# A change to a kernel

A Trainium2 kernel in raw Bass. Each change is traced through the code before it is run; then its result is given, and at the end why.

## The inputs

From the reference program:

~~~python
kernel_name = 'mk_recurrent_d2_jaxref_r8_6c4351'
~~~

The reference program's inputs, by name, type and shape:

~~~text
L0_attn_x: float32 [16, 512, 128]
L0_attn_x_proj_w: float32 [64, 128]
L0_attn_dt_proj_w: float32 [128, 32]
L0_attn_dt_proj_b: float32 [128]
L0_attn_A_log: float32 [128, 16]
L0_attn_D: float32 [128]
L0_attn_x_proj_b_w: float32 [64, 128]
L0_attn_dt_proj_b_w: float32 [128, 32]
L0_attn_dt_proj_b_b: float32 [128]
L0_attn_A_b_log: float32 [128, 16]
L0_attn_D_b: float32 [128]
L0_ffn_router_w: float32 [128, 8]
L0_ffn_w1: float32 [128, 512]
L0_ffn_b1: float32 [512]
L0_ffn_w2: float32 [512, 128]
L0_ffn_b2: float32 [128]
L1_attn_W_in: float32 [384, 128]
L1_attn_W_zxbcdt: float32 [772, 128]
L1_attn_conv_w: float32 [512, 4]
L1_attn_conv_b: float32 [512]
L1_attn_dt_bias: float32 [4]
L1_attn_A_log: float32 [4]
L1_attn_D_param: float32 [4]
L1_attn_norm_pre_w: float32 [128]
L1_attn_norm_gated_w: float32 [256]
L1_attn_W_out: float32 [128, 256]
L1_ffn_wqkv: float32 [2, 128, 1536]
L1_ffn_q_scale: float32 [2, 64]
L1_ffn_k_scale: float32 [2, 64]
L1_ffn_wo: float32 [2, 512, 128]
L1_ffn_ln_g: float32 [2, 128]
L1_ffn_ln_b: float32 [2, 128]
L1_ffn_w1: float32 [2, 128, 682]
L1_ffn_b1: float32 [2, 682]
L1_ffn_w2: float32 [2, 341, 128]
L1_ffn_b2: float32 [2, 128]
~~~

## The kernel

This version passes the check below. Parts that the changes do not touch are left out, as marked.

~~~python
from contextlib import ExitStack
import numpy as np
import concourse.bass as bass
from concourse import mybir
F32 = mybir.dt.float32
BF16 = mybir.dt.bfloat16
I32 = mybir.dt.int32
ALU = mybir.AluOpType
ACT = mybir.ActivationFunctionType
AX = mybir.AxisListType
NB, T, D = 16, 512, 128
P = 128
NT = T // P
# ... lines 14 to 16 left out
HM, PM, DI = 4, 64, 256
TAPS = 4
HA, DH, INNER = 8, 64, 512
# ... lines 20 to 34 left out
TABLES = ("cosq", "sinq", "cosk", "sink")
# ... lines 36 to 43 left out
A_JOBS = ([("xT", "a_xT", 1), ("mean", "a_xn", 1), ("var", "a_ln", 1), ("dlow", "a_dlow", 1),
           ("bc0", "a_bcr", 1), ("bc1", "a_bcr", 2), ("z0", "a_zrel", 1), ("z1", "a_zrel", 2), ("router", "a_rd", 1)]
          + [(f"up{m}", "a_h1", m + 1) for m in range(4)] + [("rbc", "a_rbc", 1)]
# ... lines 47 to 56 stand in the diff
UNITS = [(half, g) for half in range(2) for g in range(HA // 2)]
NU = len(UNITS)
UNIT = 4
LAG_T, LAG_V = 2, 3
UNITS_END = UNIT + NU + LAG_V
for _l in range(NL):
    for _s in range(UNITS_END):
        _n = _s - UNIT
        if _s < NT:
            B_JOBS += [(f"q{_l}{_s}", "t_sin", 8 * _l + 2 * _s + 1), (f"k{_l}{_s}", "t_sin", 8 * _l + 2 * _s + 2)]
            B_JOBS += [(f"v{_l}{_w}", "t_v", 7 * _l + _w) for _w in (2 * _s + 1, 2 * _s + 2) if _w < NW]
        if 2 <= _s < 2 + NT:
            B_JOBS += [(f"qt{_l}{_s - 2}", "t_q", 8 * _l + 2 * _s - 2), (f"kt{_l}{_s - 2}", "t_k", 4 * _l + _s - 1)]
        if 0 <= _n < NU:
            B_JOBS += [(f"S{_l}_{_n}", "t_sub", NU * _l + _n + 1)]
        if LAG_T <= _n < NU + LAG_T:
            B_JOBS += [(f"PT{_l}_{_n - LAG_T}", "t_PT", NU * _l + _n - LAG_T + 1)]
    B_JOBS += [(f"wo{_l}", "f_xa", _l + 1), (f"lmean{_l}", "f_xr", _l + 1), (f"lvar{_l}", "f_ln", _l + 1)]
# ... lines 75 to 93 stand in the diff
            return a0 + (slot - b0) * (a1 - a0) // (b1 - b0)
PER = dict(load=16, store=16, a_mid=2, a_bch=2, a_bcr=2, a_zabs=2, a_zrel=2, a_top=4, a_h1=4, a_down=4,
           a_dA=2 * NS, a_Cs=2 * NS, a_bx=2 * NS, a_h=2 * NS, a_hc=2 * NS, a_yacc=2 * NS,
           m_xs=4, m_sz=2, m_ea=3, m_ld=4, m_L=4, m_M=4, m_Ce=3, m_xdt=2, m_sttmp=2, m_st=3, m_y2=2, m_y3=2,
           m_ysq=2, t_xs=2 * NL, f_xs=2 * NL, t_v=7 * NL, t_k=4 * NL, t_r=4 * NL, t_rln=4 * NL, t_clip=4 * NL, t_oT=4 * NL,
# ... lines 99 to 104 left out
def build(nc, x, wpack, cpack, mask, tables, taps, rowpack, out):
    ctx = ExitStack()
    with ctx:
# ... lines 108 to 110 left out
        def sem(name):
            if name not in sems:
                sems[name] = ctx.enter_context(nc.semaphore(name))
            return sems[name]
        def step(name, i, k=None):
            per = PER.get(name, 1)
            return sem(name), i * per + (per if k is None else k)
        def later(i):
            return not isinstance(i, int) or i > 0
        def before(name, i, k=None):
            per = PER.get(name, 1)
            return sem(name), i * per + ((per if k is None else k) - per)
        banks = [ctx.enter_context(nc.psum_tensor(f"bank{b}", [P, 512], F32)) for b in range(8)]
        y_acc, o_acc = banks[2], banks[7]
# ... lines 125 to 130 left out
        def bank(ring, job):
            return place(ring, job)[0]
# ... lines 133 to 138 left out
        def used(ring, job, i):
            return later(i) or not reader(ring, job)[1]
        def vacant(ring, job, i):
            (_, name, k), earlier = reader(ring, job)
            return before(name, i, k) if earlier else step(name, i, k)
        def full(ring, job):
            return sem(f"{ring}bank{place(ring, job)[1]}_full")
        def filled(ring, job, i):
            _, b, k, per = place(ring, job)
            return sem(f"{ring}bank{b}_full"), i * per + k + 1
# ... lines 149 to 153 left out
        def c(name, a=0, b=None, rows=slice(0, P)):
            at, n = COFF[name]
            return C[rows, at + a:at + (n if b is None else b)]
        ident = c("ident")
# ... lines 158 to 168 left out
        wz_f, wdt_f = w("mwz"), w("mwdt")
        wout_f = w("wout").rearrange("p (g n) -> p g n", g=2)
        wc_f = sb("wc_f", [TAPS, 512])
# ... lines 172 to 192 left out
        xn2 = sb("xn2", [T])
        rsB = sb("rsB", [T])
        xs0 = sb("xs0", [T + 1])
        hpad = sb("hpad", [T + 3])
# ... lines 197 to 218 left out
        vt = sb("vt", [NW - 1, INNER])
        Pm = sb("Pm", [3, T])
# ... lines 221 to 225 left out
        sq = Pm
        xsA, x2, xo = xs0, x1b, xa
        gl, ha = on, kT
        big1 = kT[:, :, :].rearrange("p q (h l) -> p q h l", h=HM)
        big2 = oT[:, :, :].rearrange("p q (h l) -> p q h l", h=HM)
        xbc, sz, y3 = vt[:, 0:4], vt[:, 4:6], PT
# ... lines 232 to 238 stand in the diff
        dtb_row = rows_b[:, 0:16]
        alog_row = rows_b[:, 16:32]
        def over(ap, n):
            return ap.unsqueeze(2).to_broadcast([ap.shape[0], ap.shape[1], n])
        def each(ap, n):
            return ap.unsqueeze(1).to_broadcast([ap.shape[0], n, ap.shape[1]])
        def wait_alone(e, name, i, k=None):
            per = PER.get(name, 1)
            value = i * per + (per if k is None else k)
            if not isinstance(i, int):
                value = e.snap(value)
# ... lines 250 to 253 left out
        def share(stage):
            at = [next(stage)]
            def upto(slot):
                while at[0] <= slot:
                    at[0] = next(stage, DONE)
# ... lines 259 to 264 stand in the diff
        def alone(stage):
            share(stage)(DONE - 1)
# ... lines 267 to 279 stand in the diff
            sp.dma_start(W[:, :], wpack).then_inc(sem("weights"), 16)
            sp.dma_start(C[:, :], cpack).then_inc(sem("consts"), 16)
            sp.dma_start(Pm[:, :, :].rearrange("p a b -> p (a b)")[:, 0:640], mask).then_inc(sem("mask"), 16)
            for l in range(NL):
                sp.dma_start(rot[:, l], tables).then_inc(sem("tables"), 16)
            sp.dma_start(tmp1[:, 0, :], rowpack[32:32 + T].partition_broadcast(P)).then_inc(sem("scales"), 16)
            sp.dma_start(wc_f[:, :, :], taps.partition_broadcast(P)).then_inc(sem("taps"), 16)
            sp.dma_start(rows_b[:, :], rowpack[0:32].partition_broadcast(P)).then_inc(sem("rows"), 16)
            def prologue(i):
                yield PRO
                if later(i):
                    sp.wait_ge(*before("a_xT", i))
                src = x_v[i] if isinstance(i, int) else x_v[bass.ds(i, 1)].rearrange("b p q d -> (b p) q d")
                sp.dma_start(x_tok[:, :, :], src).then_inc(sem("load"), 16)
            def scan(i):
# ... lines 295 to 306 stand in the diff
            mm = nc.tensor.matmul
            pe.wait_ge(sem("setup"), SETUP)
            def prologue(i):
                yield PRO
                pe.wait_ge(*step("load", i))
                if used("A", "xT", i):
                    pe.wait_ge(*vacant("A", "xT", i))
                b = bank("A", "xT")
                for q in range(NT):
                    last = nc.tensor.transpose(b[:, q * P:(q + 1) * P], x_tok[:, q, :], ident)
                last.then_inc(full("A", "xT"), 1)
                yield PRO + 1
                pe.wait_ge(*step("a_xT", i))
                if used("A", "mean", i):
                    pe.wait_ge(*vacant("A", "mean", i))
                b = bank("A", "mean")
                mm(b[:, :], centre[:, :], xT[:, :], start=True, stop=True).then_inc(full("A", "mean"), 1)
                yield PRO + 2
                pe.wait_ge(*step("a_xsq", i))
                if used("A", "var", i):
                    pe.wait_ge(*vacant("A", "var", i))
                b = bank("A", "var")
                mm(b[:, :], inv128[:, :], xsq[:, :], start=True, stop=True).then_inc(full("A", "var"), 1)
                yield PRO + 3
                pe.wait_ge(*step("a_xn", i))
                if used("A", "dlow", i):
                    pe.wait_ge(*vacant("A", "dlow", i))
                b = bank("A", "dlow")
                mm(b[0:64, :], w("wdelta"), xn[:, :], start=True, stop=True).then_inc(full("A", "dlow"), 1)
                for d in range(2):
                    if used("A", f"bc{d}", i):
                        pe.wait_ge(*vacant("A", f"bc{d}", i))
                    b = bank("A", f"bc{d}")
                    mm(b[0:96, :], w("wbc", 96 * d, 96 * d + 96), xn[:, :],
                       start=True, stop=True).then_inc(full("A", f"bc{d}"), 1)
                yield PRO + 4
                pe.wait_ge(*step("a_dlow", i))
                for d in range(2):
                    r = slice(RK * d, RK * d + RK)
                    if used("A", f"z{d}", i):
                        pe.wait_ge(*vacant("A", f"z{d}", i))
                    b = bank("A", f"z{d}")
                    mm(b[:, :], w("dtw", rows=r), dlow[r, :], start=True, stop=True).then_inc(full("A", f"z{d}"), 1)
                if used("A", "router", i):
                    pe.wait_ge(*vacant("A", "router", i))
# ... lines 352 to 354 left out
                last.then_inc(full("A", "router"), 1)
# ... lines 356 to 383 left out
            def scan(i):
                def accumulate(k):
                    pe.wait_ge(*step("a_hc", i, k + 1))
                    if k == 0:
                        pe.wait_ge(*step("a_fo", i))
                    mm(y_acc[:, :], ident, hc[:, k % 2, :], start=(k == 0), stop=(k == 2 * NS - 1))\
                        .then_inc(sem("a_yacc"), 1)
                yield SCAN
                pe.wait_ge(*step("a_parts", i))
                for k in range(2 * NS):
                    yield SCAN + k
                    d, s = k // NS, k % NS
                    for name, o in (("B", 0), ("C", NS)):
                        if used("A", f"{name}{k}", i):
                            pe.wait_ge(*vacant("A", f"{name}{k}", i))
                        b = bank("A", f"{name}{k}")
                        mm(b[:, :], sel16[0:96, o + s:o + s + 1].to_broadcast([96, P]), parts[0:96, d, :], start=True, stop=True)\
                            .then_inc(full("A", f"{name}{k}"), 1)
                    if k >= 2:
                        accumulate(k - 2)
                yield A_END
                accumulate(2 * NS - 2)
                accumulate(2 * NS - 1)
            def norm_sum(ring, job, i, weights, rhs):
                if used(ring, job, i):
                    pe.wait_ge(*vacant(ring, job, i))
                b = bank(ring, job)
                mm(b[:, :], weights, rhs, start=True, stop=True).then_inc(full(ring, job), 1)
            def head(i):
# ... lines 413 to 419 left out
                pe.wait_ge(*step("m_xn", i))
# ... lines 421 to 426 left out
                pe.wait_ge(*step("m_h", i))
                if used("A", "mdt", i):
                    pe.wait_ge(*vacant("A", "mdt", i))
# ... lines 430 to 433 left out
                last.then_inc(full("A", "mdt"), 1)
                yield HEAD + 6
                pe.wait_ge(*step("m_dta", i))
                if used("A", "acs", i):
                    pe.wait_ge(*vacant("A", "acs", i))
                b = bank("A", "acs")
                mm(b[:, 0:16], c("tri"), dta[:, :], start=True, stop=True).then_inc(full("A", "acs"), 1)
                yield HEAD + 7
                pe.wait_ge(*step("m_acs", i))
                if used("A", "acl", i):
# ... lines 444 to 464 stand in the diff
                        pe.wait_ge(*vacant("B", f"ab{q}", i))
                    b = bank("B", f"ab{q}")
                    for h in range(HM):
                        n = q * HM + h
# ... lines 469 to 475 stand in the diff
                b = bank("B", "G")
                for q in range(NT):
                    ts = slice(q * P, (q + 1) * P)
                    last = mm(b[:, ts], xbc[:, 2, ts], xbc[:, 3, ts], start=True, stop=True)
# ... lines 480 to 493 stand in the diff
                    if used("B", f"st{q}", i):
                        pe.wait_ge(*vacant("B", f"st{q}", i))
# ... lines 496 to 502 stand in the diff
                for g in range(2):
                    if used("B", f"y{g}", i):
                        pe.wait_ge(*vacant("B", f"y{g}", i))
                    b = bank("B", f"y{g}")
                    for q in range(NT):
                        for hh in range(2):
                            h = 2 * g + hh
                            dst = b[hh * PM:(hh + 1) * PM, q * P:(q + 1) * P]
                            last = mm(dst, xdt[:, q, h, :], big2[:, q, h, :], start=True, stop=(q == 0))
# ... lines 512 to 518 stand in the diff
                for g in range(2):
                    pe.wait_ge(*step("m_ysq", i, g + 1))
                    last = mm(b[:, :], inv256[:, :], tmp2[:, g, :], start=(g == 0), stop=(g == 1))
                last.then_inc(full("B", "yss"), 1)
                if used("B", "mo", i):
                    pe.wait_ge(*vacant("B", "mo", i))
                b = bank("B", "mo")
                for g in range(2):
                    last = mm(b[:, :], wout_f[:, g, :], y3[:, g, :], start=(g == 0), stop=(g == 1))
                last.then_inc(full("B", "mo"), 1)
                for l in range(NL):
# ... lines 530 to 532 left out
                    pe.wait_ge(*step("t_xs", i, 2 * l + 2))
# ... lines 534 to 539 left out
                    def channel_major(s):
                        for kind, name in enumerate(("qt", "kt")):
                            pe.wait_ge(*step("t_qk", i, 8 * l + 2 * s + kind + 1))
                            if used("B", f"{name}{l}{s}", i):
                                pe.wait_ge(*vacant("B", f"{name}{l}{s}", i))
# ... lines 545 to 548 left out
                            last.then_inc(full("B", f"{name}{l}{s}"), 1)
                    def scores(n):
# ... lines 551 to 554 left out
                        if used("B", f"S{l}_{n}", i):
                            pe.wait_ge(*vacant("B", f"S{l}_{n}", i))
# ... lines 557 to 564 left out
                        last.then_inc(full("B", f"S{l}_{n}"), 1)
                    def turn(n):
                        pe.wait_ge(*step("t_P", i, NU * l + n + 1))
                        if used("B", f"PT{l}_{n}", i):
                            pe.wait_ge(*vacant("B", f"PT{l}_{n}", i))
                        b = bank("B", f"PT{l}_{n}")
                        for wi in range(4):
                            last = nc.tensor.transpose(b[:, wi * P:(wi + 1) * P], Pm[:, n % 3, wi * P:(wi + 1) * P], ident)
                        last.then_inc(full("B", f"PT{l}_{n}"), 1)
                    def weigh(n):
# ... lines 575 to 577 left out
                            pe.wait_ge(*step("t_v", i, 7 * l + (3 if half == 0 else 7)))
                        if n % 2 == 0:
# ... lines 580 to 586 stand in the diff
                                h = 2 * g + hh
                                to = (n % 2) * 256 + wi * WIN
                                last = mm(o_acc[hh * DH:(hh + 1) * DH, to:to + WIN],
# ... lines 590 to 592 left out
                    for s in range(UNITS_END):
# ... lines 594 to 606 left out
                    pe.wait_ge(*step("t_oT", i, 4 * l + 4))
                    if used("B", f"wo{l}", i):
                        pe.wait_ge(*vacant("B", f"wo{l}", i))
# ... lines 610 to 612 left out
                    last.then_inc(full("B", f"wo{l}"), 1)
# ... lines 614 to 621 left out
                    for m, (at, n) in enumerate(HT):
                        for kind, o in (("fg", HID), ("fa", 0)):
                            if used("B", f"{kind}{l}{m}", i):
                                pe.wait_ge(*vacant("B", f"{kind}{l}{m}", i))
                            b = bank("B", f"{kind}{l}{m}")
                            mm(b[0:n, :], w(f"w1_{l}", o + at, o + at + n), tmp1[:, 1, :], start=True, stop=True)\
                                .then_inc(full("B", f"{kind}{l}{m}"), 1)
                    yield at_l + UNITS_END + 4
                    if used("B", f"fd{l}", i):
                        pe.wait_ge(*vacant("B", f"fd{l}", i))
                    b = bank("B", f"fd{l}")
                    for m, (at, n) in enumerate(HT):
                        pe.wait_ge(*step("f_ha", i, 3 * l + m + 1))
# ... lines 635 to 649 stand in the diff
            act.wait_ge(sem("weights"), 16)
            act.wait_ge(sem("rows"), 16)
            def tables():
                nc.scalar.preload_act_table_set("natural_log_exp_and_others")
            def shifted(dst, src, name, after, i, k):
                act.wait_ge(*step(after, i, k))
                nc.scalar.copy(dst[0:64, 0:T], src[0:64, :]).then_inc(sem(name), 1)
                nc.scalar.copy(dst[64:P, 1:T + 1], src[64:P, :]).then_inc(sem(name), 1)
            tables()
            f(neg_a[:, :], w("alog"), ACT.Exp).then_inc(sem("expA"), 1)
            f(neg_am[:, :], alog_row, ACT.Exp).then_inc(sem("expA"), 1)
            act.wait_ge(sem("setup"), SETUP)
            def prologue(i):
# ... lines 663 to 665 left out
                if later(i):
                    act.wait_ge(*before("a_x1", i))
                nc.scalar.copy(xT[:, :], b[:, :]).then_inc(sem("a_xT"), 1)
# ... lines 669 to 671 left out
                if later(i):
                    act.wait_ge(*before("m_h", i))
# ... lines 674 to 679 left out
                f(rstd[:, :], xsq[:, :], ACT.Exp, scale=-0.5).then_inc(sem("a_rstd"), 1)
# ... lines 681 to 683 left out
                nc.scalar.copy(dlow[0:64, :], b[0:64, :]).then_inc(sem("a_dlow"), 1)
                for d in range(2):
                    act.wait_ge(*filled("A", f"bc{d}", i))
                    b = bank("A", f"bc{d}")
                    nc.scalar.copy(parts[0:96, d, :], b[0:96, :]).then_inc(sem("a_bch"), 1)
# ... lines 689 to 696 left out
                f(ez[:, :, :], ez[:, :, :], ACT.Exp, scale=-1.0).then_inc(sem("a_ez"), 1)
# ... lines 698 to 700 left out
                f(rt[:, 1], rt[:, 0], ACT.Exp).then_inc(sem("a_re"), 1)
# ... lines 702 to 712 left out
                nc.scalar.copy(rbc[:, :], b[:, :]).then_inc(sem("a_rbc"), 1)
# ... lines 714 to 717 left out
            def scan(i):
                yield SCAN
                act.wait_ge(*step("a_delta", i))
                for k in range(2 * NS):
                    yield SCAN + k
                    if k >= 2:
                        act.wait_ge(*step("a_h", i, k - 1))
                    f(dA[:, k % 2, :], delta[:, k // NS, :], ACT.Exp, scale=neg_a[:, k:k + 1])\
                        .then_inc(sem("a_dA"), 1)
                    act.wait_ge(*filled("A", f"C{k}", i))
                    b = bank("A", f"C{k}")
                    if k >= 2:
                        act.wait_ge(*step("a_hc", i, k - 1))
                    nc.scalar.copy(Cs[:, k % 2, :], b[:, :]).then_inc(sem("a_Cs"), 1)
            def head(i):
                yield HEAD
                act.wait_ge(*filled("A", "hmean", i))
                b = bank("A", "hmean")
                f(xsq[:, :], b[:, :], ACT.Square).then_inc(sem("m_xsq"), 1)
                yield HEAD + 1
                act.wait_ge(*filled("A", "hvar", i))
                b = bank("A", "hvar")
                f(xsq[:, :], b[:, :], ACT.Ln, bias=col_eps[:, 0:1]).then_inc(sem("m_ln"), 1)
                act.wait_ge(*step("m_ln", i))
                f(xsq[:, :], xsq[:, :], ACT.Exp, scale=-0.5).then_inc(sem("m_r"), 1)
                yield HEAD + 2
                act.wait_ge(*step("m_q", i))
                f(xc[:, :], mq[:, :], ACT.Square).then_inc(sem("m_qsq"), 1)
                yield HEAD + 3
                act.wait_ge(*filled("A", "mss", i))
                b = bank("A", "mss")
                f(xsq[:, :], b[:, :], ACT.Ln, bias=col_eps[:, 0:1]).then_inc(sem("m_qln"), 1)
                act.wait_ge(*step("m_qln", i))
                f(xsq[:, :], xsq[:, :], ACT.Exp, scale=-0.5).then_inc(sem("m_qr"), 1)
                yield HEAD + 5
                act.wait_ge(*step("m_dtz", i))
                f(dtk[:, 1], dtk[:, 0], ACT.Abs).then_inc(sem("m_dabs"), 1)
                act.wait_ge(*step("m_dabs", i))
                f(dtk[:, 2], dtk[:, 1], ACT.Exp, scale=-1.0).then_inc(sem("m_dez"), 1)
                act.wait_ge(*step("m_dez", i))
                f(dtk[:, 3], dtk[:, 2], ACT.Ln, bias=col_one[:, 0:1]).then_inc(sem("m_dln"), 1)
                yield HEAD + 7
                act.wait_ge(*filled("A", "acl", i))
                b = bank("A", "acl")
# ... lines 762 to 775 stand in the diff
                for t in range(2):
                    act.wait_ge(*filled("B", f"mz{t}", i))
# ... lines 778 to 800 stand in the diff
                act.wait_ge(*step("m_yln", i))
                f(rsB[:, :], rsB[:, :], ACT.Exp, scale=-0.5).then_inc(sem("m_yr"), 1)
                for l in range(NL):
                    at_l = LAYER + l * LAYER_SLOTS
                    for s in range(UNITS_END):
                        yield at_l + s
                        n = s - UNIT
                        if s < NT:
# ... lines 809 to 814 left out
                            for at in (2 * s + 1, 2 * s + 2):
                                if at < NW:
                                    act.wait_ge(*filled("B", f"v{l}{at}", i))
                                    b = bank("B", f"v{l}{at}")
                                    nc.scalar.copy(vt[:, at - 1, :], b[:, :]).then_inc(sem("t_v"), 1)
# ... lines 820 to 822 left out
                            f(rqk[:, s], rqk[:, s], ACT.Exp, scale=-0.5).then_inc(sem("t_r"), 1)
# ... lines 824 to 835 left out
                        if LAG_T <= n < NU + LAG_T:
# ... lines 837 to 841 left out
                            nc.scalar.copy(PT[:, k % 2, :], b[:, :]).then_inc(sem("t_PT"), 1)
                        if 0 <= n < NU:
                            act.wait_ge(*step("t_sub", i, NU * l + n + 1))
                            f(Pm[:, n % 3, :], Pm[:, n % 3, :], ACT.Exp).then_inc(sem("t_exp"), 1)
                        if LAG_V <= n < NU + LAG_V and (n - LAG_V) % 2 == 1:
# ... lines 847 to 849 left out
                            nc.scalar.copy(oT[:, g - 1:g + 1, half * 256:(half + 1) * 256],
                                           o_acc[:, :].rearrange("p (g t) -> p g t", g=2)).then_inc(sem("t_oT"), 1)
# ... lines 852 to 862 left out
                    f(rsB[:, :], rsB[:, :], ACT.Exp, scale=-0.5).then_inc(sem("f_r"), 1)
# ... lines 864 to 871 left out
                    tables()
                    yield at_l + UNITS_END + 4
                    if l + 1 < NL:
                        shifted(xs0, yB, "t_xs", "f_y", i, l + 1)
# ... lines 876 to 889 stand in the diff
            steps = [0]
            def done(ins):
# ... lines 892 to 904 left out
            dve.wait_ge(sem("tables"), 16 * NL)
# ... lines 906 to 927 left out
            def prologue(i):
# ... lines 929 to 991 left out
            def scan(i):
                yield SCAN
                dve.wait_ge(*step("a_u", i))
                for k in range(2 * NS):
                    yield SCAN + k
                    d = k // NS
                    dve.wait_ge(*filled("A", f"B{k}", i))
                    b = bank("A", f"B{k}")
                    v.tensor_tensor(bx[:, k % 2, :], u[:, d, :], b[:, :], ALU.mult).then_inc(sem("a_bx"), 1)
                    dve.wait_ge(*step("a_bx", i, k + 1))
                    dve.wait_ge(*step("a_dA", i, k + 1))
                    if k >= 2:
                        dve.wait_ge(*step("a_hc", i, k - 1))
                    o, a, b = hst[:, k % 2, :], dA[:, k % 2, :], bx[:, k % 2, :]
                    if d:
                        o, a, b = o[:, ::-1], a[:, ::-1], b[:, ::-1]
                    v.tensor_tensor_scan(o, a, b, 0.0, ALU.mult, ALU.add).then_inc(sem("a_h"), 1)
                yield A_END
                dve.wait_ge(*step("a_yacc", i))
                v.scalar_tensor_tensor(out=ys[:, :], in0=xn[:, :], scalar=dsum[:, 0:1], in1=y_acc[:, :],
                                       op0=ALU.mult, op1=ALU.add).then_inc(sem("a_y"), 1)
                dve.wait_ge(*step("a_y", i))
                dve.wait_ge(*step("a_gate", i))
                v.tensor_tensor(ys[:, :], ys[:, :], gate[:, :], ALU.mult).then_inc(sem("a_yg"), 1)
                dve.wait_ge(*step("a_yg", i))
                if later(i):
                    dve.wait_ge(*before("m_x1b", i))
                v.tensor_tensor(x1[:, :], xT[:, :], ys[:, :], ALU.add).then_inc(sem("a_x1"), 1)
            def head(i):
# ... lines 1021 to 1023 left out
                v.tensor_tensor(xn2[:, :], b[:, :], xsq[:, :], ALU.mult).then_inc(sem("m_xn"), 1)
# ... lines 1025 to 1033 left out
                v.tensor_tensor(hpad[:, 3:3 + T], mq[:, :], xsq[:, :], ALU.mult).then_inc(sem("m_h"), 1)
# ... lines 1035 to 1058 left out
                yield HEAD + 6
# ... lines 1060 to 1062 left out
                yield HEAD + 7
                dve.wait_ge(*filled("A", "acl", i))
                b = bank("A", "acl")
# ... lines 1066 to 1074 stand in the diff
                        n = q * HM + h
# ... lines 1076 to 1087 stand in the diff
                    dts = dt[:, :].rearrange("p (q h) -> p q h", q=NT)[:, :, 2 * g:2 * g + 2]
                    v.tensor_tensor(xdt[:, :, 2 * g:2 * g + 2, :],
                                    b[:, :].rearrange("p (q h d) -> p q h d", q=NT, h=2),
                                    dts.unsqueeze(3).to_broadcast([P, NT, 2, PM]), ALU.mult)\
                        .then_inc(sem("m_xdt"), 1)
# ... lines 1093 to 1100 stand in the diff
                    add = b[:, 0:256].rearrange("p (h d) -> p h d", h=HM)
                    if q == 0:
                        v.tensor_copy(st[:, 0], add).then_inc(sem("m_st"), 1)
                    else:
                        dve.wait_ge(*step("m_st", i, q))
                        v.tensor_tensor(sttmp[:, :, :], st[:, q - 1], over(etot[:, q * HM:(q + 1) * HM], PM), ALU.mult)\
# ... lines 1107 to 1119 stand in the diff
                v.tensor_tensor(tmp1[:, 0, :], b[:, :], rsB[:, :], ALU.mult).then_inc(sem("m_sm1"), 1)
                for l in range(NL):
                    xin = xn2 if l == 0 else yB
                    at_l = LAYER + l * LAYER_SLOTS
# ... lines 1124 to 1126 left out
                    for s in range(UNITS_END):
                        yield at_l + s
                        n = s - UNIT
                        if s < NT:
                            for kind, name in enumerate(("q", "k")):
# ... lines 1132 to 1138 left out
                                v.tensor_tensor(tmp1[:, kind, :].rearrange("p (h d) -> p h d", h=HA), heads,
                                                each(rot[:, l, 2 * kind, s, :], HA), ALU.mult).then_inc(sem("t_cos"), 1)
# ... lines 1141 to 1173 left out
                    if l == 0:
                        if later(i):
                            dve.wait_ge(*before("store", i))
# ... lines 1177 to 1193 left out
                    yield at_l + UNITS_END + 4
# ... lines 1195 to 1198 left out
                yield B_END
                dve.wait_ge(*step("g2", i))
# ... lines 1201 to 1207 stand in the diff
            pool.wait_ge(sem("setup"), SETUP)
            prior = []
            def prologue(i):
                yield PRO + 4
                pool.wait_ge(*step("a_mid", i))
                if prior:
                    pool.wait_ge(*prior[-1])
                g_.tensor_tensor(parts[64:96, :, :], bcr[64:96, :, :], parts[64:96, :, :], ALU.subtract)\
                    .then_inc(sem("a_parts"), 1)
                prior.append(step("a_parts", i))
            def scan(i):
                prior.clear()
                for k in range(2 * NS):
                    yield SCAN + k
                    pool.wait_ge(*step("a_h", i, k + 1))
                    pool.wait_ge(*step("a_Cs", i, k + 1))
                    if k >= 2:
                        pool.wait_ge(*step("a_yacc", i, k - 1))
                    if prior:
                        pool.wait_ge(*prior[-1])
                    g_.tensor_tensor(hc[:, k % 2, :], hst[:, k % 2, :], Cs[:, k % 2, :], ALU.mult)\
                        .then_inc(sem("a_hc"), 1)
                    prior.append(step("a_hc", i, k + 1))
            def head(i):
                prior.clear()
                yield HEAD + 2
                pool.wait_ge(*step("m_t1", i))
                pool.wait_ge(*step("m_t2", i))
                if prior:
# ... lines 1237 to 1245 stand in the diff
                        pool.wait_ge(*prior[-1])
# ... lines 1247 to 1253 stand in the diff
                    pool.wait_ge(*prior[-1])
                g_.tensor_tensor(xdd[:, :, :, :].rearrange("p q h d -> p (q h) d"),
# ... lines 1256 to 1262 stand in the diff
                    if prior:
# ... lines 1264 to 1270 stand in the diff
                g_.tensor_tensor(sm[:, :], tmp1[:, 0, :], mq[:, :], ALU.add).then_inc(sem("m_sm"), 1)
                prior.append(step("m_sm", i))
                for l in range(NL):
                    for s in range(UNITS_END):
                        yield LAYER + l * LAYER_SLOTS + s
# ... lines 1276 to 1295 left out
                        if 1 <= n < NU + 1:
                            k = n - 1
                            pool.wait_ge(*step("t_rinv", i, NU * l + k + 1))
                            pool.wait_ge(*prior[-1])
# ... lines 1300 to 1306 stand in the diff
    def put(name, a):
# ... lines 1308 to 1310 left out
    put("ident", np.eye(P, dtype=np.float32))
    put("tri", (r[:, None] <= r[None, :]).astype(np.float32))
    last = np.zeros((P, P), np.float32)
# ... lines 1314 to 1333 left out
    tables = np.zeros((P, len(TABLES), NT, DH), np.float32)
# ... lines 1335 to 1394 left out
def kernel(**inputs):
# ... lines 1396 to 1399 left out
    cp, mask, tables = shape_constants()
# ... lines 1401 to 1407 left out
~~~

## The check

Each version is built for the chip and then run in the instruction-level simulator with its race detector on. The run must end, and the outputs must be finite and agree with the reference within bounds. A version can fail by a data race, a semaphore race, a deadlock, NaN or inf, wrong values, a read of memory that it has not written, or a refusal by the build. The simulator fills memory that was never written with NaN and refuses most reads of bytes that still belong to an earlier tile. The race detector takes semaphore waits and drains, with what follows from them, as order. Queue order serves between TensorE's matmuls and transposes, except in the row-tile case below; on another engine it does not order a compute instruction's write after an earlier compute instruction's read, whatever the distance. It also counts as data races, when nothing orders them, two engines on one PSUM bank and 32-partition quadrant, reads included; two matmuls from different row tiles of one tiling mode into one bank and quadrant; and two Pool instructions in which different Q7 cores both read or both write the same 16 partitions, the cores being counted from each operand's start partition. A wait on an engine's compute instruction covers its earlier compute instructions. Most reads of SBUF or PSUM bytes last written under another tensor's name are refused, padding included.

## Change 1, to the kernel above

~~~diff
--- before.py
+++ after.py
@@ -47,10 +47,9 @@
           + [job for k in range(2 * NS) for job in ((f"B{k}", "a_bx", k + 1), (f"C{k}", "a_Cs", k + 1))]
           + [("hmean", "m_xn", 1), ("hvar", "m_ln", 1), ("mq", "m_t1", 1), ("mqr", "m_t2", 1), ("mss", "m_qln", 1),
              ("mdt", "m_dtz", 1), ("acs", "m_acs", 1), ("acl", "m_dlast", 1)])
-B_JOBS = ([(f"cx{t}", "m_xs", t + 1) for t in range(4)] + [(f"mz{t}", "m_sz", t + 1) for t in range(2)]
-          + [("ab0", "m_ld", 1)]
-          + [(f"ab{q}", "m_ea", q) for q in range(1, NT)]
-          + [("G", "m_G", 1), ("bt", "m_bt", 1), ("xt0", "m_xdt", 1), ("xt1", "m_xdt", 2)]
+B_JOBS = ([("ab0", "m_ld", 1)] + [(f"ab{q}", "m_ea", q) for q in range(1, NT)]
+          + [(f"cx{t}", "m_xs", t + 1) for t in range(4)] + [(f"mz{t}", "m_sz", t + 1) for t in range(2)]
+          + [("G", "m_M", 4), ("bt", "m_bt", 1), ("xt0", "m_xdt", 1), ("xt1", "m_xdt", 2)]
           + [(f"st{q}", "m_st", q + 1) for q in range(NT - 1)]
           + [("y0", "m_y2", 1), ("y1", "m_y2", 2), ("yss", "m_yln", 1), ("mo", "m_sm1", 1)])
 NW = T // WIN
@@ -75,19 +74,18 @@
     for _m in range(3):
         B_JOBS += [(f"fg{_l}{_m}", "f_gl", 3 * _l + _m + 1), (f"fa{_l}{_m}", "f_ha", 3 * _l + _m + 1)]
     B_JOBS += [(f"fd{_l}", "f_y", _l + 1)]
-B_JOBS += [("xo", "xo", 1)]
 SCAN = 0
 A_END = SCAN + 2 * NS
 HEAD = A_END + 1
 PRO = HEAD + 8
 A_SLOTS = PRO + 9
-LAYER = 10
+LAYER = 11
 LAYER_SLOTS = UNITS_END + 5
 B_END = LAYER + NL * LAYER_SLOTS
 B_SLOTS = B_END + 2
 DONE = A_SLOTS + B_SLOTS
-PACE = [(0, 0), (LAYER, 15), (LAYER + UNITS_END, 26), (LAYER + LAYER_SLOTS, HEAD), (LAYER + LAYER_SLOTS + 8, PRO),
-        (B_END - 1, A_SLOTS), (B_SLOTS, A_SLOTS)]
+PACE = [(0, 2), (LAYER, 16), (LAYER + UNITS_END, 28), (LAYER + LAYER_SLOTS, HEAD), (LAYER + LAYER_SLOTS + 5, PRO),
+        (LAYER + LAYER_SLOTS + UNITS_END, A_SLOTS - 1), (B_END, A_SLOTS - 1), (B_SLOTS, A_SLOTS)]
 def pace(slot):
     for (b0, a0), (b1, a1) in zip(PACE, PACE[1:]):
         if b0 <= slot <= b1:
@@ -232,7 +230,6 @@
         xdt = xdt_b[:, :, :].rearrange("p a (b h d) -> p (a b) h d", b=2, h=HM)
         xdd = xdd_b[:, :, :].rearrange("p a (b h d) -> p (a b) h d", b=2, h=HM)
         btok = Pm[:, 0, :].rearrange("p (q n) -> p q n", q=NT)
-        Gm = Pm[:, 1, :].rearrange("p (q n) -> p q n", q=NT)
         onf = on[:, :, :].rearrange("p a b -> p (a b)")
         st = onf[:, 0:768].rearrange("p (q h d) -> p q h d", q=3, h=HM)
         sttmp = onf[:, 768:1024].rearrange("p (h d) -> p h d", h=HM)
@@ -259,6 +256,7 @@
             return upto
         def both(stage_a, stage_b):
             a, b = share(stage_a), share(stage_b)
+            a(pace(0) - 1)
             for slot in range(B_SLOTS):
                 b(slot)
                 a(pace(slot + 1) - 1)
@@ -267,13 +265,14 @@
         def chain(*stages):
             for stage in stages:
                 yield from stage
-        def run(e, prologue, scan, head, stage_b):
+        def run(e, prologue, scan, head, stage_b, finish):
             alone(chain(prologue(0), scan(0), head(0), prologue(1)))
-            both(chain(scan(1), head(1), prologue(2)), stage_b(0))
+            both(chain(scan(1), head(1), prologue(2)), stage_b(0, None))
             with e.Fori(2, NB - 1) as i:
-                both(chain(scan(i), head(i), prologue(e.snap(i + 1))), stage_b(e.snap(i - 1)))
-            both(chain(scan(NB - 1), head(NB - 1)), stage_b(NB - 2))
-            alone(stage_b(NB - 1))
+                both(chain(scan(i), head(i), prologue(e.snap(i + 1))), stage_b(e.snap(i - 1), e.snap(i - 2)))
+            both(chain(scan(NB - 1), head(NB - 1)), stage_b(NB - 2, NB - 3))
+            alone(stage_b(NB - 1, NB - 2))
+            finish(NB - 1)
         block = ctx.enter_context(nc.Block())
         @block.sync
         def _(sp):
@@ -295,12 +294,15 @@
                 yield A_END
             def head(i):
                 yield HEAD
-            def stage_b(i):
-                yield B_END + 1
+            def stage_b(i, ended):
+                yield 2
+                if ended is not None:
+                    finish(ended)
+            def finish(i):
                 sp.wait_ge(*step("xo", i))
                 dst = out_v[i] if isinstance(i, int) else out_v[bass.ds(i, 1)].rearrange("b p q d -> (b p) q d")
                 sp.dma_start(dst, xo[:, :].rearrange("p (q d) -> p q d", q=NT)).then_inc(sem("store"), 16)
-            run(sp, prologue, scan, head, stage_b)
+            run(sp, prologue, scan, head, stage_b, finish)
             sp.wait_ge(sem("store"), NB * 16)
         @block.tensor
         def _(pe):
@@ -444,21 +446,9 @@
                     pe.wait_ge(*vacant("A", "acl", i))
                 b = bank("A", "acl")
                 mm(b[:, 0:16], c("lastrow"), acs[:, :], start=True, stop=True).then_inc(full("A", "acl"), 1)
-            def stage_b(i):
-                pe.wait_ge(*step("m_h", i))
-                for t in range(4):
-                    yield t // 2
-                    if used("B", f"cx{t}", i):
-                        pe.wait_ge(*vacant("B", f"cx{t}", i))
-                    b = bank("B", f"cx{t}")
-                    for k in range(TAPS):
-                        last = mm(b[:, :], wc_f[:, k, t * P:(t + 1) * P], hpad[:, k:k + T],
-                                  start=(k == 0), stop=(k == TAPS - 1))
-                    last.then_inc(full("B", f"cx{t}"), 1)
-                for t in range(2):
-                    norm_sum("B", f"mz{t}", i, wz_f[:, t * P:(t + 1) * P], hpad[:, 3:3 + T])
+            def stage_b(i, ended):
                 for q in range(NT):
-                    yield 3 + q // 2
+                    yield q // 2
                     if q == 0:
                         pe.wait_ge(*step("m_acs", i))
                     if used("B", f"ab{q}", i):
@@ -469,7 +459,21 @@
                         last = mm(b[:, h * P:(h + 1) * P], acs[:, n:n + 1].to_broadcast([P, P]), ident,
                                   start=True, stop=True)
                     last.then_inc(full("B", f"ab{q}"), 1)
-                yield 5
+                pe.wait_ge(*step("m_h", i))
+                for t in range(4):
+                    yield 2 + t
+                    if t == 0 and ended is not None:
+                        finish(ended)
+                    if used("B", f"cx{t}", i):
+                        pe.wait_ge(*vacant("B", f"cx{t}", i))
+                    b = bank("B", f"cx{t}")
+                    for k in range(TAPS):
+                        last = mm(b[:, :], wc_f[:, k, t * P:(t + 1) * P], hpad[:, k:k + T],
+                                  start=(k == 0), stop=(k == TAPS - 1))
+                    last.then_inc(full("B", f"cx{t}"), 1)
+                for t in range(2):
+                    norm_sum("B", f"mz{t}", i, wz_f[:, t * P:(t + 1) * P], hpad[:, 3:3 + T])
+                yield 6
                 pe.wait_ge(*step("m_xs", i))
                 if used("B", "G", i):
                     pe.wait_ge(*vacant("B", "G", i))
@@ -480,14 +484,14 @@
                 last.then_inc(full("B", "G"), 1)
                 for job, t in (("bt", 2), ("xt0", 0), ("xt1", 1)):
                     if job == "xt0":
-                        yield 6
+                        yield 7
                     if used("B", job, i):
                         pe.wait_ge(*vacant("B", job, i))
                     b = bank("B", job)
                     for q in range(NT):
                         last = nc.tensor.transpose(b[:, q * P:(q + 1) * P], xbc[:, t, q * P:(q + 1) * P], ident)
                     last.then_inc(full("B", job), 1)
-                yield 7
+                yield 8
                 pe.wait_ge(*step("m_bt", i))
                 pe.wait_ge(*step("m_xdd", i))
                 for q in range(3):
@@ -496,7 +500,7 @@
                     b = bank("B", f"st{q}")
                     mm(b[:, 0:256], btok[:, q, :], xdd[:, q, :, :], start=True, stop=True)\
                         .then_inc(full("B", f"st{q}"), 1)
-                yield 8
+                yield 9
                 pe.wait_ge(*step("m_M", i))
                 pe.wait_ge(*step("m_Ce", i))
                 pe.wait_ge(*step("m_st", i))
@@ -512,7 +516,7 @@
                             if q > 0:
                                 last = mm(dst, st[:, q - 1, h, :], big1[:, q, h, :], start=False, stop=True)
                     last.then_inc(full("B", f"y{g}"), 1)
-                yield 9
+                yield 10
                 if used("B", "yss", i):
                     pe.wait_ge(*vacant("B", "yss", i))
                 b = bank("B", "yss")
@@ -580,7 +584,7 @@
                             if l or n:
                                 pe.wait_ge(*step("t_oT", i, 4 * l + n // 2))
                             elif later(i):
-                                pe.wait_ge(*before("t_oT", i))
+                                pe.wait_ge(*before("xo", i))
                         for wi in range(4):
                             at = 4 * half + wi
                             for hh in range(2):
@@ -635,15 +639,12 @@
                         last = mm(b[:, :], w(f"w2_{l}", m * D, m * D + D, rows=slice(0, n)), ha[0:n, m, :],
                                   start=(m == 0), stop=(m == 2))
                     last.then_inc(full("B", f"fd{l}"), 1)
-                yield B_END + 1
+            def finish(i):
                 pe.wait_ge(*step("x2", i))
-                if used("B", "xo", i):
-                    pe.wait_ge(*vacant("B", "xo", i))
-                b = bank("B", "xo")
                 for q in range(NT):
-                    last = nc.tensor.transpose(b[:, q * P:(q + 1) * P], x2[:, q * P:(q + 1) * P], ident)
-                last.then_inc(full("B", "xo"), 1)
-            run(pe, prologue, scan, head, stage_b)
+                    last = nc.tensor.transpose(o_acc[:, q * P:(q + 1) * P], x2[:, q * P:(q + 1) * P], ident)
+                last.then_inc(sem("xo_full"), 1)
+            run(pe, prologue, scan, head, stage_b, finish)
         @block.scalar
         def _(act):
             f = nc.scalar.activation
@@ -762,14 +763,22 @@
                 f(etot[:, :], b[:, 0:16], ACT.Exp).then_inc(sem("m_etot"), 1)
                 act.wait_ge(*step("m_dlast", i))
                 f(decay[:, :], dlast[:, :], ACT.Exp).then_inc(sem("m_decay"), 1)
-            def stage_b(i):
+            def stage_b(i, ended):
+                for q in range(NT):
+                    yield q // 2
+                    act.wait_ge(*step("m_ld", i, q + 1))
+                    f(big2[:, q], big2[:, q], ACT.Exp).then_inc(sem("m_L"), 1)
+                    if q > 0:
+                        act.wait_ge(*filled("B", f"ab{q}", i))
+                        b = bank("B", f"ab{q}")
+                        f(big1[:, q], b[:, :].rearrange("p (h l) -> p h l", h=HM), ACT.Exp).then_inc(sem("m_ea"), 1)
+                yield 2
+                if ended is not None:
+                    finish(ended)
                 act.wait_ge(*step("a_x1", i))
-                if later(i):
-                    act.wait_ge(*before("x2", i))
                 nc.scalar.copy(x1b[:, :], x1[:, :]).then_inc(sem("m_x1b"), 1)
-                shifted(xs0, xn2, "t_xs", "m_xn", i, 1)
                 for t in range(4):
-                    yield 1
+                    yield 5
                     act.wait_ge(*filled("B", f"cx{t}", i))
                     b = bank("B", f"cx{t}")
                     f(xbc[:, t, :], b[:, :], ACT.Silu, bias=w("convb", t, t + 1)).then_inc(sem("m_xs"), 1)
@@ -778,23 +787,16 @@
                     b = bank("B", f"mz{t}")
                     f(sz[:, t, :], b[:, :], ACT.Silu).then_inc(sem("m_sz"), 1)
                 tables()
-                for q in range(NT):
-                    yield 3 + q // 2
-                    act.wait_ge(*step("m_ld", i, q + 1))
-                    f(big2[:, q], big2[:, q], ACT.Exp).then_inc(sem("m_L"), 1)
-                    if q > 0:
-                        act.wait_ge(*filled("B", f"ab{q}", i))
-                        b = bank("B", f"ab{q}")
-                        f(big1[:, q], b[:, :].rearrange("p (h l) -> p h l", h=HM), ACT.Exp).then_inc(sem("m_ea"), 1)
                 yield 6
+                shifted(xs0, xn2, "t_xs", "m_xn", i, 1)
                 act.wait_ge(*filled("B", "bt", i))
                 b = bank("B", "bt")
                 nc.scalar.copy(btok[:, :, :], b[:, :].rearrange("p (q n) -> p q n", q=NT)).then_inc(sem("m_bt"), 1)
-                yield 8
+                yield 9
                 for g in range(2):
                     act.wait_ge(*step("m_y3", i, g + 1))
                     f(tmp2[:, g, :], y3[:, g, :], ACT.Square).then_inc(sem("m_ysq"), 1)
-                yield 9
+                yield 10
                 act.wait_ge(*filled("B", "yss", i))
                 b = bank("B", "yss")
                 f(rsB[:, :], b[:, :], ACT.Ln, bias=col_eps[:, 0:1]).then_inc(sem("m_yln"), 1)
@@ -876,14 +878,12 @@
                 yield B_END
                 act.wait_ge(*step("f_y", i, NL))
                 f(tmp2[:, 0, :], yB[:, :], ACT.Silu).then_inc(sem("g2"), 1)
-                tables()
-                yield B_END + 1
-                act.wait_ge(*filled("B", "xo", i))
-                b = bank("B", "xo")
+            def finish(i):
+                act.wait_ge(*step("xo_full", i))
                 if later(i):
                     act.wait_ge(*before("store", i))
-                nc.scalar.copy(xo[:, :], b[:, :]).then_inc(sem("xo"), 1)
-            run(act, prologue, scan, head, stage_b)
+                nc.scalar.copy(xo[:, :], o_acc[:, :]).then_inc(sem("xo"), 1)
+            run(act, prologue, scan, head, stage_b, finish)
         @block.vector
         def _(dve):
             v = nc.vector
@@ -1066,9 +1066,9 @@
                 dve.wait_ge(*step("m_etot", i))
                 dve.wait_ge(*step("m_acs", i))
                 v.tensor_tensor(dlast[:, :], b[:, 0:16], acs[:, :], ALU.subtract).then_inc(sem("m_dlast"), 1)
-            def stage_b(i):
+            def stage_b(i, ended):
                 for q in range(NT):
-                    yield 3 + q // 2
+                    yield q // 2
                     dve.wait_ge(*filled("B", f"ab{q}", i))
                     b = bank("B", f"ab{q}")
                     for h in range(HM):
@@ -1076,12 +1076,12 @@
                         last = v.tensor_scalar(big2[:, q, h, :], b[:, h * P:(h + 1) * P], acs[:, n:n + 1], 0.0,
                                                ALU.subtract, ALU.min)
                     last.then_inc(sem("m_ld"), 1)
-                yield 5
+                yield 6
                 dve.wait_ge(*filled("B", "G", i))
                 b = bank("B", "G")
-                v.tensor_tensor(Gm[:, :, :], b[:, :].rearrange("p (q l) -> p q l", q=NT), each(c("tri"), NT),
-                                ALU.mult).then_inc(sem("m_G"), 1)
-                yield 6
+                G = b[:, :].rearrange("p (q l) -> p q l", q=NT)
+                v.tensor_tensor(G, G, each(c("tri"), NT), ALU.mult).then_inc(sem("m_G"), 1)
+                yield 7
                 for g in range(2):
                     dve.wait_ge(*filled("B", f"xt{g}", i))
                     b = bank("B", f"xt{g}")
@@ -1093,8 +1093,8 @@
                 dve.wait_ge(*step("m_G", i))
                 for q in range(NT):
                     dve.wait_ge(*step("m_L", i, q + 1))
-                    v.tensor_tensor(big2[:, q], big2[:, q], each(Gm[:, q, :], HM), ALU.mult).then_inc(sem("m_M"), 1)
-                yield 7
+                    v.tensor_tensor(big2[:, q], big2[:, q], each(G[:, q, :], HM), ALU.mult).then_inc(sem("m_M"), 1)
+                yield 8
                 for q in range(NT - 1):
                     dve.wait_ge(*filled("B", f"st{q}", i))
                     b = bank("B", f"st{q}")
@@ -1107,13 +1107,13 @@
                             .then_inc(sem("m_sttmp"), 1)
                         dve.wait_ge(*step("m_sttmp", i, q))
                         v.tensor_tensor(st[:, q], sttmp[:, :, :], add, ALU.add).then_inc(sem("m_st"), 1)
-                yield 8
+                yield 9
                 for g in range(2):
                     dve.wait_ge(*filled("B", f"y{g}", i))
                     b = bank("B", f"y{g}")
                     v.scalar_tensor_tensor(out=tmp1[:, g, :], in0=xbc[:, g, :], scalar=w("mD", g, g + 1), in1=b[:, :],
                                            op0=ALU.mult, op1=ALU.add).then_inc(sem("m_y2"), 1)
-                yield 9
+                yield 10
                 dve.wait_ge(*filled("B", "mo", i))
                 b = bank("B", "mo")
                 dve.wait_ge(*step("m_yr", i))
@@ -1201,7 +1201,9 @@
                 v.tensor_tensor(tmp1[:, 0, :], sm[:, :], tmp2[:, 0, :], ALU.mult).then_inc(sem("x2a"), 1)
                 dve.wait_ge(*step("x2a", i))
                 v.tensor_tensor(x2[:, :], x1b[:, :], tmp1[:, 0, :], ALU.add).then_inc(sem("x2"), 1)
-            run(dve, prologue, scan, head, stage_b)
+            def finish(i):
+                pass
+            run(dve, prologue, scan, head, stage_b, finish)
         @block.gpsimd
         def _(pool):
             g_ = nc.gpsimd
@@ -1237,9 +1239,9 @@
                     pool.wait_ge(*prior[-1])
                 g_.tensor_tensor(mq[:, :], xc[:, :], xsq[:, :], ALU.add).then_inc(sem("m_q"), 1)
                 prior.append(step("m_q", i))
-            def stage_b(i):
+            def stage_b(i, ended):
                 prior.clear()
-                yield 5
+                yield 6
                 for q in range(1, NT):
                     pool.wait_ge(*step("m_ea", i, q))
                     if prior:
@@ -1247,7 +1249,7 @@
                     g_.tensor_tensor(big1[:, q], big1[:, q], each(xbc[:, 3, q * P:(q + 1) * P], HM), ALU.mult)\
                         .then_inc(sem("m_Ce"), 1)
                     prior.append(step("m_Ce", i, q))
-                yield 6
+                yield 7
                 pool.wait_ge(*step("m_xdt", i))
                 pool.wait_ge(*step("m_decay", i))
                 if prior:
@@ -1256,7 +1258,7 @@
                                  xdt[:, :, :, :].rearrange("p q h d -> p (q h) d"), over(decay[:, :], PM), ALU.mult)\
                     .then_inc(sem("m_xdd"), 1)
                 prior.append(step("m_xdd", i))
-                yield 8
+                yield 9
                 for g in range(2):
                     pool.wait_ge(*step("m_y2", i, g + 1))
                     pool.wait_ge(*step("m_sz", i, g + 1))
@@ -1264,7 +1266,7 @@
                         pool.wait_ge(*prior[-1])
                     g_.tensor_tensor(y3[:, g, :], tmp1[:, g, :], sz[:, g, :], ALU.mult).then_inc(sem("m_y3"), 1)
                     prior.append(step("m_y3", i, g + 1))
-                yield 9
+                yield 10
                 pool.wait_ge(*step("m_sm1", i))
                 if prior:
                     pool.wait_ge(*prior[-1])
@@ -1300,7 +1302,9 @@
                             windows = Pm[:, k % 3, :].rearrange("p (w j) -> p w j", w=4)
                             g_.tensor_tensor(windows, windows, over(rinv[:, k % 2, :], P), ALU.mult).then_inc(sem("t_P"), 1)
                             prior.append(step("t_P", i, NU * l + k + 1))
-            run(pool, prologue, scan, head, stage_b)
+            def finish(i):
+                pass
+            run(pool, prologue, scan, head, stage_b, finish)
 SETUP = 7 + 4 + 3 + 2 + TAPS + 1 + 2 + len(TABLES) * NL
 def shape_constants():
     cp = np.zeros((P, CCOLS), np.float32)
~~~

### Trace

1. The diff in order.
- B_JOBS: `ab*` now comes before `cx*` and `mz*`; G's release becomes `("G", "m_M", 4)`; job `xo` is gone.
- LAYER 10 to 11, PACE reshaped, `Gm` view of `Pm[:, 1]` removed.
- `both` first runs `a(pace(0) - 1)`; `run` takes `finish`, and `stage_b` takes `ended`.
- SP: the store moves to `finish`, called at slot 2 of the next stage B.
- PE: ab at slots 0-1, cx at 2-5, G/bt at 6, xt at 7, st at 8, y at 9, yss/mo at 10. The final transposes go to `o_acc` (bank 7) with `xo_full`; the o_acc wait becomes `before("xo", i)`.
- ACT: `m_L`/`m_ea` at slots 0-1, `finish` and x1b at 2, Silu `m_xs`/`m_sz` at 5, `shifted` at 6. The `before("x2")` wait and one `tables()` are removed.
- DVE: slots renumbered; G is multiplied in place in its PSUM bank.
- Pool: slots 5, 6, 8, 9 become 6, 7, 9, 10.

2. Image indices. The calls are stage_b(0, None); in the loop, stage_b(i-1, i-2) for i = 2..NB-2; then stage_b(NB-2, NB-3), stage_b(NB-1, NB-2), finish(NB-1). With NB = 16, finish runs for 0, then 1..12, 13, 14 and 15. Each image is finished once. At i = 2, `before("store", 0)` asks for 0, which is harmless.

3. PACE by hand. UNITS_END = 4+8+3 = 15 and LAYER_SLOTS = 20. The B points are 0, 11, 26, 31, 36, 46, B_END, B_SLOTS and rise for NL = 2. pace(0)=2, pace(5)=2+70//11=8, pace(6)=2+84//11=9. Stage A slot 8 therefore runs after stage B slot 5 on every engine. No division by zero appears.

4. Does x1b still have its write-after-read order? x2 is x1b. ACT's `finish(ended)` waits `xo_full`, incremented on PE's last transpose of x2, before `nc.scalar.copy(x1b...)`. That also covers DVE's writing of x2. For image 0 nothing was there before. Closed.

5. o_acc. PE's transposes follow its own wait on `step("t_oT", i, 4*l+4)`, so ACT has read the old contents. The next image's first weigh waits `before("xo", i)` = i, meaning ACT's copies for images 0..i-1 are done. xo (xa) is rewritten in layer 0 only behind `before("store", i)` = 16*i, and SP issues store i-1 at slot 2. All three uses are ordered.

6. G in PSUM. `v.tensor_tensor(G, G, each(c("tri"), NT), ALU.mult)` has one fp32 PSUM input and an fp32 PSUM output, legal for VectorE by the Trainium skill's PSUM page. DVE waits `m_G` before reading G back. Could holding the bank until m_M 4 deadlock? The ring size line is left out; y_acc = bank 2 and o_acc = bank 7 suggest banks 3-6 for B, so G's bank passes to st0. PE wants it at slot 8, while DVE's m_M sits at slot 7 and needs `m_L` from slots 0-1, `m_G` and, ahead of it in DVE's order, xt0 and xt1, which PE issues before st0. No cycle on that layout. With three banks, xt1 would need it while DVE waits for xt1 before m_M, but the printed numbering does not point there.

7. Other ring handovers with four banks: cx0 follows ab0 (m_ld 1), and cx1..3 follow ab1..3 (m_ea 1..3). ACT waits m_ld q+1 before its m_ea read, so DVE's read of the bank is covered too. mz0 follows cx0 (m_xs 1), bt follows cx3 and xt0 follows mz0. Job order matches PE issue order.

8. big1 = kT and big2 = oT are written at slots 0-1 now. Old readers of ha (kT) and oT are PE matmuls before fd; ACT waited f_y for the last layer and DVE waited g2 before x2. Both are ordered after fd.

9. ACT order changed: earlier `m_xs` was incremented before any `m_ea`; now `m_ea` comes at slots 0-1 and `m_xs` at slot 5. Who relied on the old order? Readers of xbc: PE waits `m_xs` explicitly at slot 6. DVE's y2 reads xbc after y is full, which follows PE's `m_xs` wait. Pool reads `each(xbc[:, 3, q * P:(q + 1) * P], HM)`, and its waits are `pool.wait_ge(*step("m_ea", i, q))` and the prior one, with `prior.clear()` at the top. No `m_xs` wait is printed there. In the old version a wait on m_ea 1 covered all four Silu writes; in the new one it covers none of them.

10. Does some other wait close it? In `both`, at stage B slot 5 ACT issues the Silus, then runs stage A slot 8: `a_Cs` for k = 8. Pool, before its stage B slot 6, runs scan slot 8 and waits `step("a_Cs", i, 9)`. That ACT instruction follows the Silus, so the wait covers them. Inside `both`, for images 0..NB-2, the read is ordered by this side path.

11. The last image: `alone(stage_b(NB - 1, NB - 2))` has no stage A partner. Pool goes to `yield 6` and waits `m_ea` at 15*3+1 = 46. ACT reached that at slot 0. Between it and the Silu of xbc[:, 3] stand finish(14), the x1b copy and the PE convolutions cx0..cx3. Pool's `finish` is `pass`. Pool's earlier waits, from head and prologue of image 15 or stage B of image 14, all precede these Silus. So Pool reads `vt[:, 3]` while ACT has still to write it: an unordered read and write, with stale layer data in the product.

12. Remaining: `tables()` after g2 is dropped; the Trainium skill says the back end places a load before activations that need one, so this alters speed. `shifted` at slot 6 follows finish, so old xs0 readers are done. The waits guarding hpad and xn2 in head are left out.

13. Weighing: step 11 is missing order on every schedule for image 15; the race detector should report Pool's m_Ce read of xbc[:, 3] against ACT's m_xs write. Wrong values would follow from the same place but rank later. A deadlock rests only on an unprinted ring size. The forecast is a data race.

Verdict before the run: it fails with a data race (chance of passing: 5 in 100).

### Result

The version failed with a data race.

~~~text
RaceCondition: Single-core race (core 0)
WRITE(vt) without proper synchronization with prior op READ(vt) which is Pool instruction #1375, but this WRITE is only synchronized with Pool instructions through #1374.
Prior Instruction I-11128 :  PL TensorTensor wait:S[m_ea]>=46 out=[dt.float32@kT_set+512:[[2048, 128], [1, 512]]] in=[dt.float32@kT_set+512:[[2048, 128], [1, 512]], dt.float32@vt_set+1664:[[3584, 128], [0, 4], [1, 128]]] op=AluOpType.mult  update:S[m_Ce]++1
Current Instruction I-6439 : ACT Activation wait:S[Bbank3_full]>=437 out=[dt.float32@vt_set+1536:[[3584, 128], [1, 512]]] in=[dt.float32@bank6_set:[[512, 128], [1, 512]], dt.float32@W_set+2488:[[8996, 128], [1, 1]], 1, 0] func=ActivationFunctionType.Silu  update:S[m_xs]++1
~~~

## Trying a fix

Steps 9 and 11 found it. Pool #1375 reads `vt_set+1664`, the q = 1 part of `xbc[:, 3]`, behind `m_ea` 46 alone; ACT's Silu still has to write `vt_set+1536`. Pool needs a wait on all four `m_xs` increments, 64 for image 15.

~~~diff
--- before.py
+++ after.py
@@ -1243,4 +1243,5 @@
                 prior.clear()
                 yield 6
+                pool.wait_ge(*step("m_xs", i))
                 for q in range(1, NT):
                     pool.wait_ge(*step("m_ea", i, q))
~~~

The new wait puts every `m_xs` Silu write before Pool's three products in each image, without help from stage A. ACT reaches `m_xs` at slot 5 after PE's convolutions, and neither waits for the `m_Ce` of this image before that, so no cycle appears. No count or space changes. The remaining risk is a second race in the last image, hidden by this one, or a left-out line; the printed handovers of `kT`, `oT` and bank 7 look ordered. Chance of passing: 90 in 100.

The patched version passed the check.

The patched version passed, which confirms that the `m_xs` wait was the missing order and adds no deadlock; it was not run on a chip. It cures the fault. The count of `step("m_xs", i)` ends at the fourth Silu, the very write that Pool reads, so little is given up: Pool can no longer start the `m_Ce` products on `m_ea` alone. The printed code shows no other place to mend.

## Why change 1 failed

The check takes a wait on an engine's compute instruction as covering that engine's earlier compute instructions, and nothing later. Before the change ACT issued its Silus ahead of the `m_ea` Exps, so Pool's `m_ea` wait covered them without naming `m_xs`.

A chip would be harmed too: the Trainium skill's overview says the engines run in parallel and synchronize only through semaphores, so Pool can multiply by bytes that ACT has yet to write.

The trace in hindsight. The forecast was right, and by the real cause; steps 9 and 11 decided it. One remark is loose: step 8 places the old readers of ha before fd, but the fd matmuls themselves read `ha[0:n, m, :]`; ACT's f_y wait follows fd, so the conclusion of step 8 stands. Step 10's side path (pace(6) = 2+84//11 = 9, so scan slot 8 and `a_Cs` 9) agrees with the report naming image 15. Step 6 rested on an unprinted ring size; the message puts the cx3 result in bank6 under `Bbank3_full`, which fits banks 3 to 6, and the patched version keeps the same G hold and passes, so that doubt closes. The pass does not contradict what step 12 left open, the left-out waits on hpad and xn2.

To carry over. When a change reorders one engine's increments, list every consumer that waited on the later one and also read what the earlier one wrote. Check the peeled last iteration separately, where interleaved waits of another stage no longer help.
